# A change to a kernel

A Trainium2 kernel in raw Bass. Each change is traced through the code before it is run; then its result is given, and at the end why.

## The inputs

From the reference program:

~~~python
kernel_name = 'mk_seq_postln_d1_jaxref_r8_4d5402'
~~~

The reference program's inputs, by name, type and shape:

~~~text
L0_attn_x: float32 [16, 512, 128]
L0_attn_Win: float32 [772, 128]
L0_attn_conv_w: float32 [512, 4]
L0_attn_conv_b: float32 [512]
L0_attn_dt_bias: float32 [4]
L0_attn_A_log: float32 [4]
L0_attn_D: float32 [4]
L0_attn_norm_w: float32 [256]
L0_attn_Wout: float32 [128, 256]
L0_ffn_centroids: float32 [8, 128]
L0_ffn_W1: float32 [8, 128, 512]
L0_ffn_b1: float32 [8, 512]
L0_ffn_W2: float32 [8, 512, 128]
L0_ffn_b2: float32 [8, 128]
~~~

## The kernel

This version passes the check below. Parts that the changes do not touch are left out, as marked.

~~~python
from contextlib import ExitStack
import concourse.bass as bass
from concourse import mybir
from concourse.alu_op_type import AluOpType as ALU
F32 = mybir.dt.float32
BF16 = mybir.dt.bfloat16
I32 = mybir.dt.int32
U32 = mybir.dt.uint32
ACT = mybir.ActivationFunctionType
AX_X = mybir.AxisListType.X
P = 128
SEQS, TOKS = 16, 512
NC = TOKS // P
H, HD = 4, 64
DI = H * HD
CC = DI // P
XC = CC + 2
TAPS = 4
E, FF = 8, 512
FB = FF // P
# ... lines 21 to 27 stand in the diff
REGION = TOKENS + P
TILES = 2 * TOKENS // P + E - 1
EARLY = 10
# ... lines 31 to 33 left out
SEGS = 2 * E
assert FULL <= 2 * TOKS * EARLY // P - (E - 1)
assert COVER >= 2 * TOKS * EARLY // P + (E - 1) and COVER % 8 == 0
# ... lines 37 to 45 stand in the diff
POS_STEPS = 1
# ... lines 47 to 52 stand in the diff
class Seq:
    def __init__(self, half, off):
        self.half, self.off = half, off
# ... lines 56 to 60 left out
def wait(eng, sem, value):
    if not isinstance(value, int) or value > 0:
        eng.wait_ge(sem, value)
def build(nc, t, out):
    ctx = ExitStack()
    with ctx:
        def sb(name, shape, dt=F32):
            return ctx.enter_context(nc.sbuf_tensor(name, shape, dt))
        def bank(name):
            return ctx.enter_context(nc.psum_tensor(name, [P, 512], F32))
        def sem(name):
            return ctx.enter_context(nc.semaphore(name))
        sorted_rows = nc.dram_tensor("sorted_rows", [SPARE + E * P, ROW], F32, kind="Internal").ap()
        tile_list = nc.dram_tensor("tile_list", [TILES, 2], I32, kind="Internal").ap()
# ... lines 75 to 81 stand in the diff
        conv_b = sb("conv_b_sb", [P, XC])
        skip = sb("skip", [P, CC])
        norm_w = sb("norm_w_sb", [P, CC])
        dt_bias = sb("dt_bias_sb", [P, H])
        neg_a = sb("neg_a", [P, H])
# ... lines 87 to 90 left out
        ident = sb("ident", [P, P])
        upto = sb("upto", [P, P])
        after = sb("after", [P, P])
        before_b = sb("before_b", [P, P], BF16)
        ones = sb("ones", [P, P])
# ... lines 96 to 107 left out
        x_logits = sb("x_logits", [P, SEQS, NC, E])
        xT = sb("xT", [P, SEQS, TOKS])
# ... lines 110 to 118 left out
        S = [sb(f"S{i}", [KS, P], BF16) for i in range(2)]
# ... lines 120 to 125 left out
        L = [sb(f"L{i}", [P, H, P]) for i in range(2)]
# ... lines 127 to 147 left out
        turned = sb("turned", [P, TOKS])
# ... lines 149 to 189 left out
        v, ev = (L[0][:, 2 * k:2 * k + 2, :].rearrange("p h s -> p (h s)") for k in range(2))
# ... lines 191 to 209 left out
        pl = [bank(f"pl{i}") for i in range(2)]
        p4 = bank("p4")
        p5 = bank("p5")
        p6 = bank("p6")
        p7 = bank("p7")
        h_bank = (pl[0], pl[1], p5)
        def y_bank(j):
            return (p6, p7)[j % 2]
        w_in = sem("w_in")
        w_early = sem("w_early")
# ... lines 220 to 225 stand in the diff
        const_step = sem("const_step")
        pool_const = sem("pool_const")
        seq_in = [sem(f"seq_in{i}") for i in range(SEQS)]
        xres_in = [sem(f"xres_in{i}") for i in range(2)]
        names_pe = ("xT_psum", "dt_psum", "proj_psum", "z_psum", "sums_psum", "diff_psum", "G_psum",
                    "tr_psum", "B0_psum", "off_psum", "y_psum", "state_psum", "ss_psum", "out_psum",
                    "rank_psum", "S_psum")
        (xT_psum, dt_psum, proj_psum, z_psum, sums_psum, diff_psum, G_psum, tr_psum, B0_psum, off_psum, y_psum,
         state_psum, ss_psum, out_psum, rank_psum, S_psum) = [sem(n) for n in names_pe]
        names_act = ("xT_ready", "abs_done", "ev_ready", "L_ready", "tap0_done", "Btok_ready", "sq_done", "cur_ready", "S_ready",
                     "rowB_ready", "eg_ready", "decays_ready", "xc_ready", "sz_ready",
                     "xD_ready")
        (xT_ready, abs_done, ev_ready, L_ready, tap0_done, Btok_ready, sq_done, cur_ready, S_ready, rowB_ready,
         eg_ready, decays_ready, xc_ready, sz_ready, xD_ready) = [sem(n) for n in names_act]
# ... lines 240 to 243 left out
        (x1_ready, Gm_ready, M_ready, Xdt_ready, v_ready, yv_ready, state_ready, sp_step, a_ready,
         tap_done, conv_done, carried_ready, ln_step, ve_ready, shift_ready, u_ready, gate_step, chosen_ready,
         ms_ready, pos_step, rank_read, rows_ready, parts_ready, split_step) = [sem(n) for n in names_dve]
        names_pool = ("slot_ready", "place_step", "picks_made", "Xdd_ready", "decayed_ready", "g_ready", "rms_ready", "rstd_ready", "scaled_ready")
        (slot_ready, place_step, picks_made, Xdd_ready, decayed_ready, g_ready, rms_ready, rstd_ready, scaled_ready) = [sem(n) for n in names_pool]
# ... lines 249 to 260 left out
        fetched = sem("fetched")
        (sT_psum, w1e_ready, h_psum, hT_ready, ye_psum, ye_ready) = [sem(n) for n in names_b]
        fin_out = [sem(f"fin_out{i}") for i in range(FIN)]
        last_half = sem("last_half")
        (moe_sum, fin_step, fve_ready, frs_ready, fnb_ready, fout_ready) = [
            sem(n) for n in ("moe_sum", "fin_step", "fve_ready", "frs_ready", "fnb_ready", "fout_ready")]
        W_EARLY = 6
        W_LOADS = 5
        MOE_W_LOADS = 3
        CONSTS = 5
        def wait_apart(eng, sem, value):
            if not isinstance(value, int):
                value = eng.to_reg(value)
            eng.wait_ge(const_ready, CONSTS)
            eng.wait_ge(sem, value)
        block = ctx.enter_context(nc.Block())
        x_seq = t["x"].rearrange("b (c p) d -> b p c d", p=P)
        out_seq = out.rearrange("b (p c) d -> b p c d", p=P)
        moe_seq = moe_rows.rearrange("(k b p c) d -> b p k c d", k=2, b=SEQS, p=P)
        def tokens(ap, n=H):
# ... lines 281 to 295 stand in the diff
            return (p5, 0) if n == 1 else (p4, 2 * P)
        def heads(ap):
            return ap.rearrange("p (h d) -> p h d", h=H)
        def is_last(s, k):
            return isinstance(s.n, int) and s.n > SEQS - 1 - k
        def slots(eng, slot_fn):
            for k in range(-1, SEQS):
                slot_fn(Seq(0, k), 0 <= k < SEQS, k < SEQS - 1, k > 0)
        def table_known(eng, j):
            eng.wait_ge(table_in, 16 if j < FULL else 32)
        def expert_of(eng, j):
            table_known(eng, j)
            return eng.value_load(table[0:1, 2 * j + 1:2 * j + 2], min_val=0, max_val=E - 1)
        def write_pads(eng, experts):
            eng.wait_ge(pads_known, 1)
            for k in experts:
                at = eng.value_load(pad_at[0:1, k:k + 1], min_val=k * REGION, max_val=k * REGION + TOKENS)
                eng.dma_start(sorted_rows[bass.ds(at, P), :], pad_tile[:, :]).then_inc(pads_in, 16)
        @block.sync
        def _(dq):
# ... lines 316 to 348 left out
            def load_rows(j):
# ... lines 350 to 352 left out
                at = dq.value_load(table[0:1, 2 * j:2 * j + 1], min_val=0, max_val=SPARE + (E - 2) * P)
# ... lines 354 to 403 left out
        def _(pe):
            def project_block(q, k):
                if k == 0:
                    wait(pe, sz_ready, CC * (q.n - 1) + 1)
                else:
                    wait(pe, conv_done, XC * q.n + k - 1)
                pe.matmul(pj[k % 2][:, :], w_xbc[:, k * P:(k + 1) * P], xT[:, q.n, :],
                          start=True, stop=True).then_inc(proj_psum, 1)
            def z_block(q, k):
                if k > 0:
                    wait(pe, carried_ready, (NC - 1) * q.n)
                else:
                    pe.wait_ge(conv_done, XC * q.n + 3)
                pe.matmul((pj[0], p6)[k][:, :], w_z[:, k * P:(k + 1) * P], xT[:, q.n, :],
                          start=True, stop=True).then_inc(z_psum, 1)
            def turn_parts(q, o):
                pe.matmul(o, parts[:, q.n, :], ident_b[:, :], start=True, stop=True).then_inc(S_psum, 1)
            def exponents(q, c):
                n = NC * q.n + c
                if c == 0:
                    pe.wait_ge(S_ready, q.n + 1)
                wait(pe, M_ready, n - 1)
                pe.matmul(pl[c % 2][:, :], ident_b[:, :], too_early[:, :].unsqueeze(1).broadcast_to([P, H, P]),
                          start=True, stop=False, skip_group_check=True)
                pe.matmul(pl[c % 2][:, :], S[q.par][:, :], pick_s[:, c, :], start=False, stop=False,
                          skip_group_check=True)
                for h in range(H):
                    mm = pe.matmul(pl[c % 2][:, h * P:(h + 1) * P], pick_t[:, c * H + h, :], S[q.par][:, :],
                                   start=False, stop=True, skip_group_check=True)
# ... lines 433 to 454 stand in the diff
                pe.matmul(p6[:, 2 * P:2 * P + E], ones[:, :], w_gate[:, :], start=True, stop=True).then_inc(fold_psum, 1)
            def turn_w_out():
                pe.wait_ge(const_step, 4)
                for k in range(CC):
                    mm = pe.transpose(p4[:, (k + 1) * P:(k + 2) * P], w_out[:, k, E:OUTW], ident[:, :])
                mm.then_inc(fold_psum, 1)
            def fold_w_out():
                pe.wait_ge(folded, 1)
                for k in range(CC):
                    mm = pe.matmul(p4[:, 3 * P + k * E:3 * P + (k + 1) * E], turned[:, k * P:(k + 1) * P],
                                   w_dt[:, H:DT], start=True, stop=True)
                mm.then_inc(fold_psum, 1)
            def turn_first_x(q):
                o, at = x0_bank(q.n)
                pe.wait_ge(xc_ready, XC * q.n + CC)
                for k in range(CC):
                    mm = pe.transpose(o[:, at + k * P:at + (k + 1) * P], xc[q.par][:, k, 0:P], ident[:, :])
                mm.then_inc(tr_psum, 1)
            def sums(lo, hi, masks, done):
                for k, mask in enumerate(masks):
                    w = (hi - lo) * NC * H
                    at = k * w if done < 3 else OUTW
                    mm = pe.matmul(p4[:, at:at + w], mask[:, :], vals[:, lo:hi, 1, :],
                                   start=True, stop=True, skip_group_check=True)
                mm.then_inc(sums_psum, 1)
            def enter_all():
                q = Seq(0, 0)
                pe.wait_ge(pool_const, 2)
                enter_x(0)
# ... lines 484 to 520 stand in the diff
                wait(pe, ms_ready, q.n)
                for c in range(NC):
                    tok = slice(c * P, (c + 1) * P)
                    mm = pe.matmul(p7[:, tok], xc[q.par][:, CC, tok], xc[q.par][:, CC + 1, tok],
                                   start=True, stop=True)
                mm.then_inc(G_psum, 1)
            def ranks(r):
                picked = chosen[:, :, :].rearrange("p c e -> p (c e)")
                pe.wait_ge(chosen_ready, r.n + 1)
                pe.matmul(p4[:, E:(NC + 1) * E], ones_b[:, :], picked, start=True, stop=True)
                pe.matmul(p4[:, 0:NC * E], before_b[:, :], picked, start=False, stop=True,
                          skip_group_check=True)
                for k in range(1, NC):
                    mm = pe.matmul(p4[:, (k + 1) * E:(NC + 1) * E], ones_b[:, :], picked[:, 0:(NC - k) * E],
                                   start=False, stop=True, skip_group_check=True)
                mm.then_inc(rank_psum, 1)
            def transpose_rows(j):
                pe.wait_ge(xs_in[j % RING], 16 * (j // RING + 1))
                wait(pe, fetched, j - 1)
                pe.transpose(pj[j % 2][:, 0:P], xs[j % RING][:, 0:P], ident[:, :]).then_inc(sT_psum, 1)
            def up(j):
# ... lines 542 to 545 left out
                for f in range(FB):
                    mm = pe.matmul(h_bank[j % 3][:, f * P:(f + 1) * P], w1e[j % 4][:, f * P:(f + 1) * P],
                                   sT[j % 4], start=True, stop=True)
                mm.then_inc(h_psum, 1)
            def down(j):
# ... lines 551 to 553 left out
                for f in range(FB):
                    mm = pe.matmul(y_bank(j)[:, 0:P], hT[j % 4][:, f, :], w2[:, bass.ds(e, 1), f, :].rearrange("p e d -> p (e d)"),
                                   start=(f == 0), stop=(f == FB - 1))
                mm.then_inc(ye_psum, 1)
            def slot_pe(s, scan, project, route):
# ... lines 559 to 561 left out
                    return
                for c in range(NC):
                    tok = slice(c * P, (c + 1) * P)
# ... lines 565 to 572 stand in the diff
                        wait(pe, Btok_ready, (NC - 1) * s.n + c)
                        if c == 0:
                            wait(pe, x1_ready, NC * s.n)
                        if c == 0:
                            pe.transpose(p5[:, CC * P:(CC + 1) * P], xc[s.par][:, CC, tok],
                                         ident[:, :]).then_inc(B0_psum, 1)
                            if s.n == 1:
                                turn_first_x(s)
                        else:
                            for k in range(CC):
                                mm = pe.transpose(p5[:, k * P:(k + 1) * P], xc[s.par][:, k, tok], ident[:, :])
                            if c + 1 < NC:
                                mm = pe.transpose(p5[:, CC * P:(CC + 1) * P], xc[s.par][:, CC, tok], ident[:, :])
                            mm.then_inc(tr_psum, 1)
                        if c > 0:
                            pe.wait_ge(state_ready, (NC - 1) * s.n + c)
                            pe.matmul(p6[:, 0:DI], xc[s.par][:, CC + 1, tok], state[(c - 1) % 2][:, :],
                                      start=True, stop=True).then_inc(off_psum, 1)
# ... lines 591 to 597 stand in the diff
                            wait(pe, rank_read, r.n)
                        else:
                            turn_w_out()
                        turn_parts(q, p4[0:KS, 0:P])
                    if not route and c == 2:
                        pe.wait_ge(S_ready, q.n + 1)
                        fold_w_out()
                    if scan:
# ... lines 606 to 609 left out
                        for h in range(H):
                            half = slice((h % 2) * HD, (h % 2 + 1) * HD)
                            mm = pe.matmul(p7[half, (h // 2) * P:(h // 2 + 1) * P],
                                           Xdt[c % 2][:, h * HD:(h + 1) * HD], M[c % 2][:, h, :],
                                           start=(h < 2), stop=(c == 0), skip_group_check=True)
                        if c > 0:
                            pe.wait_ge(carried_ready, (NC - 1) * s.n + c)
                            for k in range(CC):
                                mm = pe.matmul(p7[:, k * P:(k + 1) * P], carried[:, k * P:(k + 1) * P],
# ... lines 619 to 637 left out
                if scan:
                    pe.wait_ge(sq_done, NC * (s.n + 1))
                    pe.wait_ge(yv_ready, NC * (s.n + 1))
                    for c in range(NC):
                        for k in range(CC):
                            mm = pe.matmul(p7[:, c * PADN:(c + 1) * PADN], ysq[:, k, c * P:(c + 1) * P],
                                           ones[:, 0:PADN], start=(k == 0), stop=(k == CC - 1))
                    mm.then_inc(ss_psum, 1)
                if scan:
# ... lines 647 to 650 left out
                    for c in range(NC):
# ... lines 652 to 661 left out
                        o, at = out_place(c)
                        for k in range(CC):
                            mm = pe.matmul(o[:, at:at + OUTW], gt[:, k, c * P:(c + 1) * P],
# ... lines 665 to 693 left out
        def _(act):
            act.dma_start(neg_a[:, :], t["A_log"]).then_inc(a_log_in, 16)
            for dst, name in ((w_dt[:, 0:H], "w_dt"), (w_gate[:, :], "w_gate"), (conv_b[:, :], "conv_b")):
                act.dma_start(dst, t[name]).then_inc(w_early, 16)
            for dst, name in ((norm_w[:, :], "norm_w"), (b1[:, :], "b1")):
                act.dma_start(dst, t[name]).then_inc(w_in, 16)
            act.wait_ge(a_log_in, 16)
            act.activation(neg_a[:, :], neg_a[:, :], ACT.Exp).then_inc(const_step, 1)
            def exp_exponents(n, c):
                act.wait_ge(diff_psum, n + 1)
                act.activation(pl[c % 2][:, :], pl[c % 2][:, :], ACT.Exp).then_inc(L_ready, 1)
            def enter_x(q):
# ... lines 706 to 716 stand in the diff
                    act.wait_ge(x1_ready, NC)
                at = OUTW if done == 3 else 0
                act.activation(vals[:, lo:hi, first:last, :],
# ... lines 720 to 729 stand in the diff
                act.copy(turned[:, 0:CC * P], p4[:, P:(CC + 1) * P]).then_inc(folded, 1)
            def keep_folded():
                act.wait_ge(fold_psum, 3)
                act.copy(w_out[:, :, 0:E], p4[:, 3 * P:3 * P + CC * E].rearrange("p (k e) -> p k e", e=E)).then_inc(folded, 1)
            def set_current(q):
                wait(act, Xdt_ready, NC * (q.n - 1))
                wait(act, Xdd_ready, (NC - 1) * (q.n - 1))
                wait(act, decayed_ready, (NC - 2) * (q.n - 1))
                wait(act, carried_ready, (NC - 1) * (q.n - 1))
# ... lines 739 to 745 stand in the diff
            def keep_parts(q, o):
                act.wait_ge(S_psum, q.n + 1)
                wait(act, diff_psum, NC * (q.n - 1))
                act.copy(S[q.par][:, :], o).then_inc(S_ready, 1)
            def tap0(q, c):
                act.wait_ge(proj_psum, XC * q.n + c + 1)
                wait(act, xc_ready, XC * (q.n - 1) + c + 1)
                act.activation(acc[:, c, :], pj[c % 2][:, :], ACT.Identity, bias=conv_b[:, c:c + 1],
                               scale=conv_w[:, c, TAPS - 1:TAPS]).then_inc(tap0_done, 1)
            def activate(q, k):
                act.wait_ge(conv_done, XC * q.n + k + 1)
                wait(act, y_psum, NC * (q.n - 1))
                act.activation(xc[q.par][:, k, :], acc[:, k, :], ACT.Silu).then_inc(xc_ready, 1)
            def skip_part(q, k):
                act.wait_ge(xc_ready, XC * q.n + k + 1)
                wait(act, yv_ready, NC * (q.n - 1))
                act.activation(xD[q.par][:, k, :], xc[q.par][:, k, :], ACT.Identity,
                               scale=skip[:, k:k + 1]).then_inc(xD_ready, 1)
            def keep_products(q):
                act.wait_ge(G_psum, q.n + 1)
                wait(act, M_ready, NC * q.n)
                act.copy(Gm[:, :, :], p7[:, :].rearrange("p (c k) -> p c k", c=NC)).then_inc(Gm_ready, 1)
            def gate_part(q, k):
                act.wait_ge(z_psum, CC * q.n + k + 1)
                wait(act, g_ready, NC * (q.n - 1))
                act.activation(sz[q.par][:, k, :], (pj[0], p6)[k][:, :], ACT.Silu).then_inc(sz_ready, 1)
            def enter_all():
                q = Seq(0, 0)
                enter_x(0)
# ... lines 775 to 803 stand in the diff
                keep_products(q)
                gate_part(q, 1)
# ... lines 806 to 810 left out
            def normalise(r, k):
# ... lines 812 to 815 left out
                act.activation(rowA[r.par][:, k, E:OUTW], rowA[r.par][:, k, E:OUTW], ACT.Identity,
                               bias=shift[:, k:k + 1], scale=rstd[:, k:k + 1]).then_inc(u_ready, 1)
            def second_rows(r):
# ... lines 819 to 821 left out
                act.copy(rowB[r.par][:, :, E:OUTW], rowA[r.par][:, :, E:OUTW]).then_inc(rowB_ready, 1)
            def exp_logits(r):
                act.wait_ge(scaled_ready, r.n + 1)
                wait(act, chosen_ready, r.n)
                act.activation(eg[:, :, :], scaled[:, :, :], ACT.Exp, scale=-1.0).then_inc(eg_ready, 1)
            def slot_act(s, scan, project, route):
# ... lines 828 to 831 left out
                for c in range(NC):
# ... lines 833 to 835 left out
                    if scan and c == 1:
                        act.wait_ge(state_psum, (NC - 1) * s.n + 1)
                        wait(act, state_ready, (NC - 1) * s.n)
                        act.copy(state[0][:, :], p6[:, DI:2 * DI]).then_inc(state_ready, 1)
                    if scan and c + 1 < NC:
                        act.wait_ge(Xdt_ready, n + 1)
                        if c == 0:
# ... lines 843 to 850 stand in the diff
                        keep_parts(q, p4[0:KS, 0:P])
                    if route and c == 1:
                        for k in range(NC):
                            normalise(r, k)
                    if project:
                        tap0(q, c)
# ... lines 857 to 860 left out
                    if not route and c == 1:
# ... lines 862 to 887 left out
            def finish(n, half):
# ... lines 889 to 893 left out
                for c in range(NC // 2 * half, NC // 2 * (half + 1)):
                    act.activation(result(n)[:, c, :], summed(n)[:, c, :], ACT.Identity,
                                   bias=fnb[n][:, c:c + 1],
                                   scale=frs[n][:, c:c + 1]).then_inc(fout_ready, 1)
# ... lines 898 to 922 left out
        def _(dve):
            def chain(s, base):
                count = [base]
                def link(ins, apart=False):
                    count[0] = count[0] + 1
                    ins.then_inc(s, 1)
                    if apart:
                        wait_apart(dve, s, count[0])
                    else:
# ... lines 932 to 938 stand in the diff
            dve.memset(neg_half[:, :], -0.5).then_inc(const_ready, 1)
            dve.wait_ge(const_step, 1)
            link(dve.tensor_scalar(neg_a[:, :], neg_a[:, :], -1.0, None, ALU.mult))
            dve.wait_ge(w_early, 16 * W_EARLY)
            dve.wait_ge(fold_psum, 1)
            link(dve.scalar_tensor_tensor(out=w_dt[:, H:DT], in0=p6[:, 2 * P:2 * P + E], scalar=-1.0 / P,
                                          in1=w_gate[:, :], op0=ALU.mult, op1=ALU.add))
            def weigh_out():
                dve.wait_ge(w_in, 16 * W_LOADS)
                for k in range(CC):
                    ins = dve.tensor_scalar(w_out[:, k, E:OUTW], w_out[:, k, E:OUTW], norm_w[:, k:k + 1], None, ALU.mult)
                link(ins)
            def tap(q, k, j):
                done = (TAPS - 2) * (XC * q.n + k)
                if j == 1:
                    dve.wait_ge(tap0_done, XC * q.n + k + 1)
                else:
                    dve.wait_ge(tap_done, done + j - 1)
                ins = dve.scalar_tensor_tensor(
                    out=acc[:, k, j:TOKS], in0=pj[k % 2][:, 0:TOKS - j],
                    scalar=conv_w[:, k, TAPS - 1 - j:TAPS - j], in1=acc[:, k, j:TOKS],
                    op0=ALU.mult, op1=ALU.add)
                if j < TAPS - 1:
# ... lines 962 to 989 stand in the diff
                    ins = dve.tensor_scalar(pp, wsq, 1.0 / LOG_TERMS[0], None, ALU.mult)
                elif k < 10:
                    ins = dve.scalar_tensor_tensor(out=pp, in0=pp, scalar=1.0 / LOG_TERMS[k - 4], in1=wsq,
                                                   op0=ALU.add, op1=ALU.mult)
                elif k == 10:
# ... lines 995 to 1001 stand in the diff
                        in1=mx.rearrange("p (n e) -> p n e", n=seqs), op0=ALU.mult, op1=ALU.add)
                else:
                    ins = dve.tensor_tensor(
                        vals[:, lo:hi, 1, :].rearrange("p n (c h) -> p n c h", h=H),
                        vals[:, lo:hi, 0, :].rearrange("p n (c h) -> p n c h", h=H),
                        neg_a[:, :].unsqueeze(1).unsqueeze(1).broadcast_to([P, seqs, NC, H]), ALU.mult)
                ins.then_inc(sp_step if k < SP_STEPS else a_ready, 1)
            def split(g, lo, hi):
                sums = p4[:, 0:(hi - lo) * NH].rearrange("p (n e) -> p n e", e=NH)
                high, mid, low = (parts[:, lo:hi, Q * k:Q * k + NH] for k in range(3))
                link = chain(split_step, 3 * g)
                dve.wait_ge(sums_psum, g + 1)
                dve.wait_ge(decays_ready, g + 1)
# ... lines 1015 to 1017 left out
                dve.tensor_tensor(low, rest[:, lo:hi, :], mid, ALU.subtract).then_inc(parts_ready, 1)
# ... lines 1019 to 1036 left out
            def residual(s):
# ... lines 1038 to 1042 left out
                for c in range(NC):
                    o, at = out_place(c)
# ... lines 1045 to 1048 left out
            def statistics(s):
                dve.wait_ge(x1_ready, NC * (s.n + 1))
                wait(dve, u_ready, NC * s.n)
                for k in range(NC):
                    ins = dve.bn_stats(st[:, k, :], rowA[s.par][:, k, E:OUTW])
                ins.then_inc(ln_step, 1)
                wait_apart(dve, ln_step, LN_STEPS * s.n + 1)
                for k in range(NC):
                    ins = dve.bn_aggr(mv[:, k, :], st[:, k, :])
# ... lines 1058 to 1139 left out
            def late_jumps():
                first = starts[:, :, :].rearrange("p k e -> p (k e)")[:, 0:SEGS + 1]
# ... lines 1142 to 1153 left out
            def weigh(j):
# ... lines 1155 to 1158 left out
                dve.tensor_tensor(ye[j % 8], y_bank(j)[:, 0:P],
                                  b2[:, bass.ds(expert[j], 1), :].rearrange("p e d -> p (e d)"),
                                  ALU.add).then_inc(biased, 1)
                dve.wait_ge(biased, j + 1)
                dve.scalar_tensor_tensor(out=ye[j % 8], in0=ye[j % 8], scalar=xs[k][:, P + 1:P + 2],
                                         in1=xs[k][:, 0:P], op0=ALU.mult, op1=ALU.add).then_inc(ye_ready, 1)
# ... lines 1165 to 1183 stand in the diff
                    mask_chunk(s, 0)
                for c in range(NC):
                    n = NC * s.n + c
                    if project and c > 0:
                        tap(q, c - 1, 1)
                    if scan:
                        dve.wait_ge(tr_psum, n + 1)
                        wait(dve, Xdd_ready, (NC - 1) * s.n + max(c - 1, 0))
                        o, at = x0_bank(s.n) if c == 0 else (p5, 0)
                        dve.tensor_tensor(heads(Xdt[c % 2][:, :]), heads(o[:, at:at + DI]),
                                          per_head(cur[s.par][:, 0, :], c), ALU.mult).then_inc(Xdt_ready, 1)
                    if route and c == 0:
                        statistics(r)
                    if scan and c > 0:
                        dve.wait_ge(off_psum, (NC - 1) * s.n + c)
                        dve.tensor_tensor(heads(carried[:, :]), heads(p6[:, 0:DI]),
                                          per_head(cur[s.par][:, 2, :], c),
                                          ALU.mult).then_inc(carried_ready, 1)
# ... lines 1202 to 1205 left out
                    if project and c > 0:
                        tap(q, c - 1, 3)
                    if scan:
# ... lines 1209 to 1212 left out
                        dve.tensor_tensor(yv[c % 2][:, :, :], p7[:, 0:DI].rearrange("p (k d) -> p k d", k=CC),
                                          xD[s.par][:, :, c * P:(c + 1) * P], ALU.add).then_inc(yv_ready, 1)
                    if scan and 0 < c < NC - 1:
                        dve.wait_ge(state_psum, (NC - 1) * s.n + c + 1)
                        if c > 0:
# ... lines 1218 to 1225 stand in the diff
                        if s.n - 2 == EARLY - 1:
                            count_rows(EARLY)
                    if (s.n, c) in ((SEQS - 2, 3), (SEQS - 1, 0)):
                        early_table(s.n == SEQS - 1)
                for j in range(1, TAPS):
                    if project:
                        tap(q, NC - 1, j)
                    if route and j < 3:
                        gate_values(r, j - 1)
                if not route:
                    split(1, G0, SEQS)
# ... lines 1237 to 1267 left out
            def out_statistics(n):
                dve.wait_ge(fin_step, FIN_STEPS * n + 1)
                for c in (*range(ON_POOL, NC), *range(ON_POOL)):
                    if c == 0:
                        dve.wait_ge(moe_sum, n + 1)
                    ins = dve.bn_stats(fst[n][:, c, :], summed(n)[:, c, :])
                ins.then_inc(fin_step, 1)
            def out_moments(n):
                wait_apart(dve, fin_step, FIN_STEPS * n + 2)
                for c in range(NC):
                    ins = dve.bn_aggr(fmv[n][:, c, :], fst[n][:, c, :])
# ... lines 1279 to 1343 left out
        def _(pool):
# ... lines 1345 to 1386 left out
            pool.iota(pad_tile[:, P:P + 1].bitcast(I32), pattern=[[0, 1]], base=2 * TOKENS,
                      channel_multiplier=1).then_inc(const_ready, 1)
            def make_picks():
                step(pool.tensor_tensor(which[:, :], ident[0:KS, 0:NH], ident[0:KS, Q:Q + NH], ALU.add))
                step(pool.tensor_tensor(which[:, :], which[:, :], ident[0:KS, 2 * Q:2 * Q + NH], ALU.add))
                step(pool.tensor_copy(pick_t[:, :, :], which[:, :].unsqueeze(2).broadcast_to([KS, NH, P])))
# ... lines 1393 to 1398 stand in the diff
                pool.wait_ge(sz_ready, CC * (s.n + 1))
                wait(pool, out_psum, s.n)
                pool.tensor_tensor(gt[:, :, c * P:(c + 1) * P], yv[c % 2][:, :, :],
                                   sz[s.par][:, :, c * P:(c + 1) * P], ALU.mult).then_inc(g_ready, 1)
            def place_rows(r):
                done = [PLACE_STEPS * r.n]
                def link(ins):
                    done[0] += 1
                    ins.then_inc(place_step, 1)
# ... lines 1408 to 1435 left out
            def decay_state(s, c):
                pool.wait_ge(state_ready, (NC - 1) * s.n + c)
                pool.tensor_tensor(heads(decayed[:, :]), heads(state[(c - 1) % 2][:, :]),
                                   per_head(cur[s.par][:, 4, :], c), ALU.mult).then_inc(decayed_ready, 1)
            def decay_x(s, c):
                pool.wait_ge(Xdt_ready, NC * s.n + c + 1)
                wait(pool, state_psum, (NC - 1) * s.n + c - 1)
                pool.tensor_tensor(heads(Xdd[c % 2][:, :]), heads(Xdt[c % 2][:, :]),
                                   per_head(cur[s.par][:, 3, :], c), ALU.mult).then_inc(Xdd_ready, 1)
            def root_rows(r):
# ... lines 1446 to 1450 left out
                pool.tensor_tensor(scaled[:, :, :], rowA[r.par][:, :, 0:E],
                                   rstd[:, :].unsqueeze(2).broadcast_to([P, NC, E]), ALU.mult).then_inc(scaled_ready, 1)
                pool.tensor_tensor(shift[:, :], mv[:, :, 0], rstd[:, :], ALU.mult).then_inc(shift_ready, 1)
            def slot_pool(s, scan, project, route):
                q, r = s.plus(1), s.plus(-1)
                old = s.plus(-2)
# ... lines 1457 to 1462 stand in the diff
                    decay_x(s, 0)
                if route:
                    root_rows(r)
# ... lines 1466 to 1519 left out
            for j in range(TILES):
                for r, first in ((Seq(0, SEQS - 2), 2), (Seq(0, SEQS - 1), 27)):
                    at, step = divmod(j - first, 3)
# ... lines 1523 to 1551 left out
        w_dt=arr(win[:, DI + XC * P:]),
# ... lines 1553 to 1558 left out
        dt_bias=arr(np.broadcast_to(np.asarray(L0_attn_dt_bias), (P, H))),
# ... lines 1560 to 1572 left out
~~~

## The check

Each version is built for the chip and then run in the instruction-level simulator with its race detector on. The run must end, and the outputs must be finite and agree with the reference within bounds. A version can fail by a data race, a semaphore race, a deadlock, NaN or inf, wrong values, a read of memory that it has not written, or a refusal by the build. The simulator fills memory that was never written with NaN and refuses most reads of bytes that still belong to an earlier tile. The race detector takes semaphore waits and drains, with what follows from them, as order. Queue order serves between TensorE's matmuls and transposes, except in the row-tile case below; on another engine it does not order a compute instruction's write after an earlier compute instruction's read, whatever the distance. It also counts as data races, when nothing orders them, two engines on one PSUM bank and 32-partition quadrant, reads included; two matmuls from different row tiles of one tiling mode into one bank and quadrant; and two Pool instructions in which different Q7 cores both read or both write the same 16 partitions, the cores being counted from each operand's start partition. A wait on an engine's compute instruction covers its earlier compute instructions. Most reads of SBUF or PSUM bytes last written under another tensor's name are refused, padding included.

## Change 1, to the kernel above

~~~diff
--- before.py
+++ after.py
@@ -21,7 +21,7 @@
 EPS = 1e-5
 DT = H + E
 OUTW = E + P
-G1 = 10
+GROUP = 4
 PADN = 96
 TOKENS = SEQS * TOKS
 ROW = P + 2
@@ -37,9 +37,10 @@
 SPARE = E * REGION
 LOG_TERMS = (13, 11, 9, 7, 5, 3)
 SP_STEPS = 13
+SP_AHEAD = 9
 LN_STEPS = 2
 GATE_STEPS = 6
-G0 = 2
+G0 = GROUP
 Q = 32
 KS = 3 * Q
 NH = NC * H
@@ -47,6 +48,7 @@
 PLACE_STEPS = 5
 FIN_STEPS = 3
 ON_POOL = 1
+X_POOL = ()
 FIN = 4
 FIN_TILES = 4
 FIN_AT = COVER + 7
@@ -75,7 +77,7 @@
         moe_rows = nc.dram_tensor("moe_rows", [2 * TOKENS, P], F32, kind="Internal").ap()
         w_z = sb("w_z", [P, DI])
         w_xbc = sb("w_xbc", [P, XC * P])
-        w_dt = sb("w_dt", [P, PADN])
+        w_dt = sb("w_dt", [P, Q])
         w_gate = sb("w_gate", [P, E])
         w_out = sb("w_out", [P, CC, OUTW])
         conv_w = sb("conv_w_sb", [P, XC, TAPS])
@@ -220,6 +222,8 @@
         moe_w_in = sem("moe_w_in")
         a_log_in = sem("a_log_in")
         gates_in = sem("gates_in")
+        steps_kept = sem("steps_kept")
+        xT_moved = sem("xT_moved")
         fold_psum = sem("fold_psum")
         folded = sem("folded")
         const_ready = sem("const_ready")
@@ -281,15 +285,12 @@
             return ap.rearrange("p (c h) -> p c h", h=n)
         def per_head(ap, c):
             return ap[:, c * H:(c + 1) * H].unsqueeze(2).broadcast_to([P, H, HD])
-        def dt_place(q):
-            if q < G0:
-                return p6, NC * DT * q
-            if q < G1:
-                return pl[1], NC * DT * (q - G0)
-            return p4, P + NC * DT * (q - G1)
-        def dt_block(lo, hi):
-            o, at = dt_place(lo)
-            return o[:, at:at + (hi - lo) * NC * DT].rearrange("p (c e) -> p c e", e=DT)
+        def by_seq(ap):
+            return ap.rearrange("p (c n e) -> p n c e", c=NC, e=Q)
+        def x_turned(eng, n):
+            moved = sum(k < n for k in X_POOL)
+            wait(eng, xT_ready, n - moved)
+            wait(eng, xT_moved, moved)
         def out_place(c):
             return (p5, c * OUTW) if c + 1 < NC else (p4, 0)
         def x0_bank(n):
@@ -433,22 +434,24 @@
                 mm.then_inc(diff_psum, 1)
             def enter_x(q):
                 pe.wait_ge(seq_in[q], 16)
-                wait(pe, xT_ready, q - 1)
+                x_turned(pe, q - 1)
                 for c in range(NC):
                     mm = pe.transpose((p5, p7)[q % 2][:, c * P:(c + 1) * P], land[q][:, c, :], ident[:, :])
                 mm.then_inc(xT_psum, 1)
-            def enter_dt(q):
-                pe.wait_ge(xT_ready, q + 1)
-                if q == 0:
+            def steps_of(b):
+                x_turned(pe, GROUP * (b + 1))
+                if b == 0:
                     pe.wait_ge(const_step, 3)
-                if q == G1:
-                    pe.wait_ge(decays_ready, 1)
-                    pe.wait_ge(parts_ready, 1)
-                o, first = dt_place(q)
+                wait(pe, steps_kept, b)
+                for g in range(GROUP):
+                    mm = pe.matmul(pl[1][Q * g:Q * (g + 1), :], w_dt[:, :], xT[:, GROUP * b + g, :],
+                                   start=True, stop=True, skip_group_check=True)
+                mm.then_inc(dt_psum, 1)
+            def turn_steps(b):
+                pe.wait_ge(steps_kept, b + 1)
+                wait(pe, gates_in, b)
                 for c in range(NC):
-                    at = first + c * DT
-                    mm = pe.matmul(o[:, at:at + PADN], xT[:, q, c * P:(c + 1) * P], w_dt[:, :],
-                                   start=True, stop=True, skip_group_check=True)
+                    mm = pe.transpose(p6[:, c * P:(c + 1) * P], turned[:, c * P:(c + 1) * P], ident[:, :])
                 mm.then_inc(dt_psum, 1)
             def sum_gates():
                 pe.wait_ge(const_step, 2)
@@ -484,37 +487,43 @@
                 enter_x(1)
                 pe.wait_ge(w_early, 16 * W_EARLY)
                 sum_gates()
-                enter_dt(0)
+                x_turned(pe, 1)
                 project_block(q, 0)
-                enter_dt(1)
+                enter_x(2)
+                enter_x(3)
                 project_block(q, 1)
-                enter_x(2)
-                for k in range(3, SEQS):
+                enter_x(4)
+                steps_of(0)
+                enter_x(5)
+                turn_steps(0)
+                enter_x(6)
+                project_block(q, 2)
+                enter_x(7)
+                enter_x(8)
+                steps_of(1)
+                project_block(q, 3)
+                turn_steps(1)
+                for k in range(9, 13):
                     enter_x(k)
-                    enter_dt(k - 1)
-                    if k == 5:
-                        pe.wait_ge(const_ready, CONSTS)
-                        pe.wait_ge(a_ready, 1)
-                        sums(0, G0, (upto, after, ones), 1)
-                        project_block(q, 2)
-                    elif k == 7:
-                        pe.wait_ge(parts_ready, 1)
-                        pe.wait_ge(v_ready, 1)
-                        pe.wait_ge(gates_in, 1)
-                        turn_parts(q, p6[0:KS, P:2 * P])
-                        project_block(q, 3)
-                    elif k == 9:
-                        pe.wait_ge(picks_made, 1)
-                        exponents(q, 0)
-                    elif k == 11:
-                        pe.wait_ge(w_in, 16 * W_LOADS)
-                        z_block(q, 0)
-                enter_dt(SEQS - 1)
-                pe.wait_ge(S_ready, 1)
+                steps_of(2)
+                enter_x(13)
+                turn_steps(2)
+                pe.wait_ge(const_ready, CONSTS)
+                pe.wait_ge(a_ready, 1)
+                sums(0, G0, (upto, after, ones), 1)
+                enter_x(14)
+                pe.wait_ge(parts_ready, 1)
+                turn_parts(q, p4[0:KS, 2 * P:3 * P])
+                enter_x(15)
+                pe.wait_ge(picks_made, 1)
+                exponents(q, 0)
+                pe.wait_ge(w_in, 16 * W_LOADS)
+                z_block(q, 0)
+                steps_of(3)
+                turn_steps(3)
+                pe.wait_ge(gates_in, SEQS // GROUP)
                 z_block(q, 1)
                 inner_products(q)
-                pe.wait_ge(v_ready, 2)
-                pe.wait_ge(gates_in, 3)
                 turn_first_x(q)
             def inner_products(q):
                 pe.wait_ge(xc_ready, XC * (q.n + 1))
@@ -565,8 +574,7 @@
                     n = NC * s.n + c
                     if scan and c != 1 and (c + 1 < NC or project):
                         if not route and c == 0:
-                            pe.wait_ge(v_ready, 2)
-                            pe.wait_ge(gates_in, 2)
+                            pe.wait_ge(steps_kept, SEQS // GROUP)
                         exponents(s if c + 1 < NC else q, (c + 1) % NC)
                     if scan:
                         pe.wait_ge(Xdt_ready, n) if not isinstance(n, int) or n > 0 else None
@@ -591,7 +599,7 @@
                     if project:
                         project_block(q, c)
                     if project and c == 1:
-                        if q.n == G0:
+                        if s.n == 1:
                             pe.wait_ge(parts_ready, 2)
                             pe.wait_ge(decays_ready, 3)
                         if route:
@@ -706,11 +714,11 @@
                 act.wait_ge(xT_psum, q + 1)
                 act.copy(xT[:, q, :], (p5, p7)[q % 2][:, :]).then_inc(xT_ready, 1)
             def enter_dt(g, lo, hi):
-                w = (hi - lo) * NC * H
-                act.wait_ge(v_ready, g + 1)
-                act.activation(ev[:, 0:w], v[:, 0:w], ACT.Abs).then_inc(abs_done, 1)
+                e = ev[:, lo * NH:hi * NH]
+                act.wait_ge(v_ready, hi // GROUP)
+                act.activation(e, v[:, lo * NH:hi * NH], ACT.Abs).then_inc(abs_done, 1)
                 act.wait_ge(abs_done, g + 1)
-                act.activation(ev[:, 0:w], ev[:, 0:w], ACT.Exp, scale=-1.0).then_inc(ev_ready, 1)
+                act.activation(e, e, ACT.Exp, scale=-1.0).then_inc(ev_ready, 1)
             def decay(done, lo, hi, first, last):
                 act.wait_ge(sums_psum, done)
                 if done == 3:
@@ -720,10 +728,9 @@
                                p4[:, at:at + (last - first) * (hi - lo) * NC * H].rearrange(
                                    "p (k n e) -> p n k e", k=last - first, e=NC * H),
                                ACT.Exp).then_inc(decays_ready, 1)
-            def keep_gates(lo, hi):
-                act.wait_ge(dt_psum, hi)
-                act.copy(x_logits[:, lo:hi, :, :].rearrange("p n c e -> p (n c) e"),
-                         dt_block(lo, hi)[:, :, H:DT]).then_inc(gates_in, 1)
+            def keep_steps(b):
+                act.wait_ge(dt_psum, 2 * b + 1)
+                act.copy(turned[:, :], pl[1][:, :]).then_inc(steps_kept, 1)
             def keep_turned():
                 act.wait_ge(fold_psum, 2)
                 act.wait_ge(S_psum, 2)
@@ -739,7 +746,7 @@
                 if isinstance(q.n, int) and q.n <= G0:
                     act.wait_ge(a_ready, 1 if q.n < G0 else 2)
                     act.wait_ge(decays_ready, 1 if q.n < G0 else 3)
-                    act.wait_ge(gates_in, 1 if q.n < G0 else 3)
+                    act.wait_ge(gates_in, 1 if q.n < G0 else SEQS // GROUP)
                 wait(act, x1_ready, NC * (q.n - 1))
                 act.copy(xres[q.par][:, :, 0:E], x_logits[:, q.n, :, :])
                 act.copy(cur[q.par][:, :, :], vals[:, q.n, :, :]).then_inc(cur_ready, 1)
@@ -775,29 +782,32 @@
                 enter_x(1)
                 act.wait_ge(w_early, 16 * W_EARLY)
                 tap0(q, 0)
+                enter_x(2)
+                enter_x(3)
+                tap0(q, 1)
+                enter_x(4)
+                keep_steps(0)
+                enter_x(5)
                 enter_dt(0, 0, G0)
-                tap0(q, 1)
-                for k in range(2, 6):
-                    enter_x(k)
-                decay(1, 0, G0, 2, 5)
-                keep_gates(0, G0)
                 tap0(q, 2)
                 enter_x(6)
-                enter_x(7)
-                keep_parts(q, p6[0:KS, P:2 * P])
+                enter_x(8)
+                keep_steps(1)
                 tap0(q, 3)
-                enter_x(8)
-                enter_x(9)
+                enter_x(10)
+                enter_x(12)
+                keep_steps(2)
+                decay(1, 0, G0, 2, 5)
+                enter_x(14)
+                keep_parts(q, p4[0:KS, 2 * P:3 * P])
+                enter_x(15)
                 exp_exponents(0, 0)
                 set_current(q)
-                for k in range(10, 12):
-                    enter_x(k)
-                keep_gates(G0, G1)
+                keep_steps(3)
+                enter_dt(1, G0, SEQS)
                 act.wait_ge(w_in, 16 * W_LOADS)
                 for k in range(XC):
                     activate(q, k)
-                    enter_x(12 + k)
-                keep_gates(G1, SEQS)
                 for k in range(CC):
                     skip_part(q, k)
                 gate_part(q, 0)
@@ -843,8 +853,6 @@
                             act.wait_ge(B0_psum, s.n + 1)
                         wait(act, state_psum, (NC - 1) * s.n + c - 1)
                         act.copy(Btok[c % 2][:, :], p5[:, CC * P:(CC + 1) * P]).then_inc(Btok_ready, 1)
-                    if not route and c == 0:
-                        enter_dt(1, G0, SEQS)
                     if s.n == 1 and c == 0:
                         decay(3, G0, SEQS, 4, 5)
                     if project and c == 1:
@@ -932,7 +940,7 @@
                         dve.wait_ge(s, count[0])
                 return link
             link = chain(const_step, 1)
-            dve.memset(w_dt[:, DT:PADN], 0.0)
+            dve.memset(w_dt[:, DT:Q], 0.0)
             dve.memset(parts[:, :, :], 0.0).then_inc(const_ready, 1)
             dve.memset(ones[:, :], 1.0).then_inc(const_ready, 1)
             dve.memset(ones_b[:, :], 1.0).then_inc(const_ready, 1)
@@ -962,28 +970,29 @@
                     ins.then_inc(tap_done, 1)
                 else:
                     ins.then_inc(conv_done, 1)
-            def enter_dt(g, lo, hi):
-                dve.wait_ge(dt_psum, hi)
-                if g == 1:
-                    dve.wait_ge(gates_in, 3)
-                for a, b in ((lo, hi),) if g == 0 else ((lo, G1), (G1, hi)):
-                    w = (b - a) * NC
-                    ins = dve.tensor_tensor(tokens(v[:, (a - lo) * NH:(b - lo) * NH]), dt_block(a, b)[:, :, 0:H],
-                                            dt_bias[:, :].unsqueeze(1).broadcast_to([P, w, H]), ALU.add)
-                ins.then_inc(v_ready, 1)
+            def enter_dt(b):
+                at = b * GROUP * NH
+                dve.wait_ge(dt_psum, 2 * b + 2)
+                dve.tensor_tensor(v[:, at:at + GROUP * NH].rearrange("p (n c h) -> p n c h", n=GROUP, h=H),
+                                  by_seq(p6[:, :])[:, :, :, 0:H],
+                                  dt_bias[:, :].unsqueeze(1).unsqueeze(1).broadcast_to([P, GROUP, NC, H]),
+                                  ALU.add).then_inc(v_ready, 1)
+                dve.tensor_copy(x_logits[:, GROUP * b:GROUP * (b + 1), :, :],
+                                by_seq(p6[:, :])[:, :, :, H:DT]).then_inc(gates_in, 1)
             def softplus_step(g, lo, hi, k):
                 seqs, w = hi - lo, (hi - lo) * NC * H
                 t1, ratio, wsq, pp, mx = (b[:, 0:w] for b in sp)
+                e = ev[:, lo * NH:hi * NH]
                 if k == 0:
                     dve.wait_ge(ev_ready, g + 1)
                 else:
                     dve.wait_ge(sp_step, SP_STEPS * g + k)
                 if k == 0:
-                    ins = dve.tensor_scalar(t1, ev[:, 0:w], 2.0, None, ALU.add)
+                    ins = dve.tensor_scalar(t1, e, 2.0, None, ALU.add)
                 elif k == 1:
                     ins = dve.reciprocal(t1, t1)
                 elif k == 2:
-                    ins = dve.tensor_tensor(ratio, t1, ev[:, 0:w], ALU.mult)
+                    ins = dve.tensor_tensor(ratio, t1, e, ALU.mult)
                 elif k == 3:
                     ins = dve.tensor_tensor(wsq, ratio, ratio, ALU.mult)
                 elif k == 4:
@@ -995,7 +1004,7 @@
                     ins = dve.scalar_tensor_tensor(out=pp, in0=pp, scalar=1.0, in1=ratio, op0=ALU.add,
                                                    op1=ALU.mult)
                 elif k == 11:
-                    ins = dve.tensor_scalar(mx, v[:, 0:w], 0.0, None, ALU.max)
+                    ins = dve.tensor_scalar(mx, v[:, lo * NH:hi * NH], 0.0, None, ALU.max)
                 elif k == 12:
                     ins = dve.scalar_tensor_tensor(
                         out=vals[:, lo:hi, 0, :], in0=pp.rearrange("p (n e) -> p n e", n=seqs), scalar=2.0,
@@ -1165,19 +1174,25 @@
             def slot_dve(s, scan, project, route):
                 q, r = s.plus(1), s.plus(-1)
                 if project and not scan:
-                    enter_dt(0, 0, G0)
                     for j in range(1, TAPS):
                         tap(q, 0, j)
+                    tap(q, 1, 1)
+                    enter_dt(0)
+                    tap(q, 1, 2)
+                    tap(q, 1, 3)
                     for k in range(SP_STEPS + 1):
                         softplus_step(0, 0, G0, k)
-                    for j in range(1, TAPS):
-                        tap(q, 1, j)
+                        if k in (1, 4, 7, 10):
+                            tap(q, 2 + k // 10, k // 3 % 3 + 1)
+                    enter_dt(1)
+                    tap(q, 3, 2)
+                    enter_dt(2)
                     split(0, 0, G0)
-                    for k in range(2, XC):
-                        for j in range(1, TAPS):
-                            tap(q, k, j)
+                    tap(q, 3, 3)
                     weigh_out()
-                    enter_dt(1, G0, SEQS)
+                    enter_dt(3)
+                    for k in range(SP_AHEAD):
+                        softplus_step(1, G0, SEQS, k)
                     return
                 if scan:
                     dve.wait_ge(cur_ready, s.n + 1)
@@ -1218,8 +1233,8 @@
                             dve.wait_ge(decayed_ready, (NC - 2) * s.n + c)
                             dve.tensor_tensor(state[c % 2][:, :], p6[:, DI:2 * DI], decayed[:, :],
                                               ALU.add).then_inc(state_ready, 1)
-                    if not route and c + 1 < NC:
-                        for k in range(5 * c, min(5 * c + 5, SP_STEPS + 1)):
+                    if not route and c == 0:
+                        for k in range(SP_AHEAD, SP_STEPS + 1):
                             softplus_step(1, G0, SEQS, k)
                     if c == 0 and s.n >= 2:
                         take_ranks(s.plus(-2))
@@ -1393,6 +1408,9 @@
                 pool.tensor_scalar(pick_s[:, :, :].rearrange("p c x -> p (c x)"),
                                    pick_t[:, :, :].rearrange("p e x -> p (e x)"), -1.0, 0.0, ALU.mult,
                                    ALU.add).then_inc(picks_made, 1)
+            def enter_x(q):
+                pool.wait_ge(xT_psum, q + 1)
+                pool.tensor_copy(xT[:, q, :], (p5, p7)[q % 2][:, :]).then_inc(xT_moved, 1)
             def gate_y(s, c):
                 n = NC * s.n + c
                 pool.wait_ge(yv_ready, n + 1)
@@ -1457,6 +1475,8 @@
                 scatters = not (isinstance(s.n, int) and s.n < 2)
                 if project and not scan:
                     make_picks()
+                    for k in X_POOL:
+                        enter_x(k)
                     return
                 if scan:
                     pool.wait_ge(cur_ready, s.n + 1)
~~~

### Trace

1. Hunks in order.
- Constants: G1 removed; GROUP=4, SP_AHEAD=9, G0=GROUP=4, X_POOL=().
- `w_dt` shrinks from [P,96] to [P,32].
- New semaphores `steps_kept` and `xT_moved`.
- `dt_place`/`dt_block` are replaced by `by_seq` and `x_turned`.
- PE: `enter_x` waits through `x_turned`; `steps_of` writes pl[1]; `turn_steps` reads `turned` and writes p6; `enter_all` is reordered.
- PE slot: the waits on v_ready and gates_in become a wait on steps_kept 4; the wait condition on parts_ready 2 becomes s.n == 1.
- ACT: `enter_dt` slices ev and v; `keep_gates` becomes `keep_steps`; `set_current` thresholds change; `enter_all` is reordered; the slot call of `enter_dt` is removed.
- DVE: the memset width changes, `enter_dt(b)` writes v and x_logits, softplus slices change, and the order changes.
- Pool: `enter_x` is added, called for k in X_POOL.

2. `w_dt` coverage. Columns 0:4 come from `act.dma_start` of "w_dt". Columns 4:12 come from the DVE `scalar_tensor_tensor`, and 12:32 from `dve.memset(w_dt[:, DT:Q], 0.0)`. PE waits w_early and `const_step` 3. const_step is 1 after the Exp, 2 after the negation and 3 after the w_dt update, which also covers the earlier memset on DVE. All 32 stationary columns are written.

3. Shape of `steps_of(0)`. K=128, M=32 and N=512 fill one bank. The outputs start at partitions 0, 32, 64 and 96, so four column tiles share pl[1] on disjoint quadrants. The Trainium skill's tensor engine page takes the column tile from the output's start partition. The row tile is the full K=128 in each, so no two different row tiles meet. Legal.

4. `turn_steps(0)` on p6. `sum_gates` wrote p6[:, 256:264], which DVE reads before const_step reaches 3. `steps_of(0)` waits that value and precedes the transposes. `turned` is written by `act.copy(turned[:, :], pl[1][:, :])`, and PE waits `steps_kept` 1. The DVE reads of p6 end with gates_in, on which `turn_steps(1)` waits for 1. For b=0 the chain holds.

5. v and ev. `v` is half of L[0], 2*128 = 256 columns. Sixteen sequences times NH=16 give 256, so the slices fit. ACT `enter_dt(0,0,4)` waits v_ready 4//4 = 1. `enter_dt(1,4,16)` waits 4, which `enter_dt(3)` on DVE supplies.

6. Who fills xT? The only writers printed are ACT `act.copy(xT[:, q, :], ...).then_inc(xT_ready, 1)` and Pool `enter_x` with xT_moved. Pool runs `for k in X_POOL`, and X_POOL is `()`, so Pool copies nothing. The illegal GpSimd read of PSUM is therefore never emitted and gives no build refusal.
ACT's calls in the new `enter_all` are 0, 1, 2, 3, 4, 5, 6, 8, 10, 12, 14 and 15. That is twelve calls. The removed lines contained `enter_x(7)`, `enter_x(9)`, `for k in range(10, 12)` and `enter_x(12 + k)`. Copies 7, 9, 11 and 13 have no replacement. Does DVE copy them? The new DVE prologue holds only taps, enter_dt, softplus, split and weigh_out. No.

7. Counting to the first use. With X_POOL empty, `moved` is 0 and `x_turned(eng, n)` is just xT_ready >= n.
- PE enter_x(2), (3) and (4) need 1, 2 and 3. `steps_of(0)` needs 4, and ACT copies 0 to 3 give exactly xT[:,0..3].
- enter_x(5) needs 4, and turn_steps(0) needs steps_kept 1, given by ACT after copy 4.
- enter_x(6) needs 5. project_block(q,2) needs conv_done 1, given by DVE taps on block 0.
- enter_x(7) needs 6, supplied by copies 0 to 5.
- enter_x(8) needs 7, supplied by copies 0 to 6. ACT reaches copy 6 after enter_dt(0) (v_ready 1, from dt_psum 2) and tap0(q,2) (proj_psum 3). All are available, so there is no block yet.
- ACT's next copy is 8, waiting xT_psum 9, which PE enter_x(8) gives. xT_ready becomes 8.

8. `steps_of(1)` waits `x_turned(pe, 8)`, satisfied by 0..6 and 8, and `steps_kept` 1. Its loop reads xT[:, 4], xT[:, 5], xT[:, 6] and xT[:, 7]. The last, g=3, reads 512 columns that nothing wrote. The count is met by sequence 8's copy standing in for 7. The simulator holds NaN there, and the matmul takes it as its moving operand. This happens on every schedule, because no instruction writes xT[:,7,:] ahead of it.

9. Does execution go further? If it does, PE needs 8 for enter_x(9) and passes. enter_x(10) needs xT_ready 9. ACT, past keep_steps(1) and tap0(q,3), sits in enter_x(10), waiting `xT_psum` 11. That 11th increment comes from PE enter_x(10). The count stays at 8, so PE and ACT wait on each other for ever. The deadlock is also certain, but later in the program.

10. Could that hang come before step 8's read? The cycle needs PE past steps_of(1), which stands ahead of enter_x(9) and enter_x(10) in PE order, and PE issues in order. ACT's wait in keep_steps(1) also needs dt_psum 3, incremented by that very group. The read comes first.

11. Remaining places. The softplus order is k = 0..8 in the prologue and 9..13 in slot 0, totalling 14 as before. Taps at k=1,4,7 give tap(q,2,1), (2,2), (2,3), and k=10 gives tap(q,3,1). Then come (3,2) and (3,3), so each tap is present once. Nothing there precedes step 8.

12. Weighing. Two certain faults share one cause, the copies 7, 9, 11 and 13 dropped from ACT while X_POOL is empty. The read of never-written xT[:,7,:] in `steps_of(1)` is met first. The PE/ACT deadlock at enter_x(10) would follow if the run were allowed to continue. The forecast is a failure by an unwritten read, with the deadlock as second candidate.

Verdict before the run: it reads memory that it has not written, or goes out of bounds (chance of passing: 2 in 100).

### Result

The version read memory that it had not written, or went out of bounds.

~~~text
RuntimeError: Attempt to read data for sbuf tensor xT (id: 40) accessed memory that's uninitialized
~~~

## Trying a fix

Steps 6 to 8 found this fault. The message's `xT` (id 40) is the moving operand of `steps_of(1)`, whose `xT[:, 7, :]` nobody writes before that read. A repair must supply copies 7, 9, 11 and 13 in order; ScalarE can read PSUM, while filling `X_POOL` cannot work.

~~~diff
--- before.py
+++ after.py
@@ -792,11 +792,15 @@
                 tap0(q, 2)
                 enter_x(6)
+                enter_x(7)
                 enter_x(8)
                 keep_steps(1)
                 tap0(q, 3)
+                enter_x(9)
                 enter_x(10)
+                enter_x(11)
                 enter_x(12)
                 keep_steps(2)
                 decay(1, 0, G0, 2, 5)
+                enter_x(13)
                 enter_x(14)
                 keep_parts(q, p4[0:KS, 2 * P:3 * P])
~~~

With sixteen copies in order, `xT_ready` n again means sequences 0 to n-1. `steps_of(1)`, `steps_of(2)` and `steps_of(3)` then get 8, 12 and 16. Before copy 13 ACT waits for `sums_psum` 1, and PE reaches those sums needing only copies 0 to 11 and then 12, so no cycle appears. The hang at `enter_x(10)` closes too. The remaining risk is a second fault in the left-out lines, such as another user of `L[0]`; a pass is likely. Chance of passing: 88 in 100.

The patched version passed the check.

The run confirms that copies 7, 9, 11 and 13 cure the unwritten read; the patched version was not run on a chip. It ends without a deadlock, but the four added lines were not tested one by one. Each added copy brings only its own wait on `xT_psum`, and all sixteen copies are again on ACT. The hook for moving copies stays idle: `X_POOL` is empty, and Pool's `enter_x` would read PSUM if it were filled, so both could be removed.

## Why change 1 failed

The deciding rule, a refusal of uninitialized reads, comes from the check; the missing writers come from the code. Before the change ACT copied all sixteen sequences in order, so each count stood for exactly the first slices.

A chip would be harmed too (not run): by the code, sequence 7's steps and gate logits would come from stale SBUF bytes, and PE and ACT would then block at their `enter_x(10)`.

The trace in hindsight. Steps 6 to 8 decided it, and they hold: twelve ACT copies, none on Pool or DVE, and a count filled by copy 8 in place of copy 7.

The result settles that the unwritten read is met. The deadlock of step 9 was not reached in the failing run. The patched version lacks it: PE's `enter_x(10)` needs nine copies, and ACT makes 0 to 8 without needing that transpose. The count of copies in steps 6 and 7 rested on no left-out lines.

To carry over. When copies are moved between engines, list the writer of every slice index over all engines, including loops over an empty tuple. Then check that the copies behind each counted wait are the very slices read, since a later copy can fill the count for a missing one.
